# A change to a kernel

A Trainium2 kernel in raw Bass. Each change is traced through the code before it is run; then its result is given, and at the end why.

## The reference

~~~python
import numpy as np
import jax
import jax.numpy as jnp
def _softmax(x, axis=-1):
    return jax.nn.softmax(x, axis=axis)
def _gelu(x):
    return jax.nn.gelu(x, approximate=True)
def _silu(x):
    return jax.nn.silu(x)
def _sigmoid(x):
    return jax.nn.sigmoid(x)
def _layernorm(x, axis=-1, eps=1e-05):
    m = jnp.mean(x, axis=axis, keepdims=True)
    v = jnp.var(x, axis=axis, keepdims=True)
    return (x - m) / jnp.sqrt(v + eps)
def _scatter_add(tgt, idx, src, axis=0):
    return tgt.at[idx].add(src)
def _segment_sum(src, seg, n):
    return jax.ops.segment_sum(src, seg, n)
kernel_name = 'mk_adaln_ffn_d1_seqx_r8_d6c93b'
def setup_inputs(seed: int=0):
    np.random.seed(seed)
    _w = jnp.asarray
    def _rec_inputs():
        import jax
        import jax.numpy as jnp
        _rk = jax.random.key(seed)
        x = -7.109e-05 + 0.9999 * jax.random.normal(jax.random.fold_in(_rk, 1), (8, 128, 128), jnp.float32)
        _lenS = 128 - jax.random.randint(jax.random.fold_in(_rk, 7), (8,), 0, max(1, 128 // 4) + 1, jnp.int32)
        _lenS2 = 128 - jax.random.randint(jax.random.fold_in(_rk, 8), (8,), 0, max(1, 128 // 4) + 1, jnp.int32)
        itok_B_0_8 = jax.random.randint(jax.random.fold_in(_rk, 11), (8,), 0, 9, jnp.int32)
        return (x, itok_B_0_8)
    x, itok_B_0_8 = _rec_inputs()
    def _L0_cond_setup():
        import jax, jax.numpy as jnp
        import numpy as np
        LN_EPS = 1e-05
        key = jax.random.key(seed)
        ks = jax.random.split(key, 8)
        B, S, H, A, L = (32, 256, 128, 32, 10)
        return {'hidden_states': jax.random.normal(ks[0], (B, S, H), dtype=jnp.float32), 'language_ids': jax.random.randint(ks[1], (B,), 0, L, dtype=jnp.int64), 'W1': jax.random.normal(ks[2], (L, H, A), dtype=jnp.float32) * (1.0 / np.sqrt(H)), 'b1': jnp.zeros((L, A), dtype=jnp.float32), 'W2': jax.random.normal(ks[3], (L, A, H), dtype=jnp.float32) * (1.0 / np.sqrt(A)), 'b2': jnp.zeros((L, H), dtype=jnp.float32), 'gamma': jnp.ones((L, H), dtype=jnp.float32), 'beta': jnp.zeros((L, H), dtype=jnp.float32)}
    _L0_cond_all = _L0_cond_setup()
    _L0_cond_in = {k: v for k, v in _L0_cond_all.items() if k in ('W1', 'b1', 'W2', 'b2', 'gamma', 'beta')}
    del _L0_cond_all
    def _L0_ffn_setup():
        import jax, jax.numpy as jnp
        import numpy as np
        S, B, D, FF, E = (128, 2, 128, 256, 8)
        key = jax.random.key(seed)
        ks = jax.random.split(key, 8)
        s = 0.02
        return {'hidden_states': jax.random.normal(ks[0], (S, B, D), dtype=jnp.float32), 'router_w': jax.random.normal(ks[1], (E, D), dtype=jnp.float32) * s, 'expert_gate': jax.random.normal(ks[2], (E, D, FF), dtype=jnp.float32) * s, 'expert_up': jax.random.normal(ks[3], (E, D, FF), dtype=jnp.float32) * s, 'expert_down': jax.random.normal(ks[4], (E, FF, D), dtype=jnp.float32) * s, 'shared_gate': jax.random.normal(ks[5], (D, FF), dtype=jnp.float32) * s, 'shared_up': jax.random.normal(ks[6], (D, FF), dtype=jnp.float32) * s, 'shared_down': jax.random.normal(ks[7], (FF, D), dtype=jnp.float32) * s}
    _L0_ffn_all = _L0_ffn_setup()
    _L0_ffn_in = {k: v for k, v in _L0_ffn_all.items() if k in ('router_w', 'expert_gate', 'expert_up', 'expert_down', 'shared_gate', 'shared_up', 'shared_down')}
    del _L0_ffn_all
    return {'x': x, 'itok_B_0_8': itok_B_0_8, 'L0_cond_W1': _L0_cond_in['W1'], 'L0_cond_b1': _L0_cond_in['b1'], 'L0_cond_W2': _L0_cond_in['W2'], 'L0_cond_b2': _L0_cond_in['b2'], 'L0_cond_gamma': _L0_cond_in['gamma'], 'L0_cond_beta': _L0_cond_in['beta'], 'L0_ffn_router_w': _L0_ffn_in['router_w'], 'L0_ffn_expert_gate': _L0_ffn_in['expert_gate'], 'L0_ffn_expert_up': _L0_ffn_in['expert_up'], 'L0_ffn_expert_down': _L0_ffn_in['expert_down'], 'L0_ffn_shared_gate': _L0_ffn_in['shared_gate'], 'L0_ffn_shared_up': _L0_ffn_in['shared_up'], 'L0_ffn_shared_down': _L0_ffn_in['shared_down']}
def reference(x, itok_B_0_8, L0_cond_W1, L0_cond_b1, L0_cond_W2, L0_cond_b2, L0_cond_gamma, L0_cond_beta, L0_ffn_router_w, L0_ffn_expert_gate, L0_ffn_expert_up, L0_ffn_expert_down, L0_ffn_shared_gate, L0_ffn_shared_up, L0_ffn_shared_down):
    import jax
    import jax.numpy as jnp
    def _L0_cond_ref(hidden_states, language_ids, W1, b1, W2, b2, gamma, beta):
        import jax, jax.numpy as jnp
        import numpy as np
        LN_EPS = 1e-05
        w1 = W1[language_ids]
        w2 = W2[language_ids]
        h = jnp.einsum('bsh,bha->bsa', hidden_states, w1) + b1[language_ids][:, None, :]
        h = jax.nn.relu(h)
        adapted = jnp.einsum('bsa,bah->bsh', h, w2) + b2[language_ids][:, None, :]
        x = hidden_states + adapted
        mean = jnp.mean(x, axis=-1, keepdims=True)
        var = jnp.mean(jnp.square(x - mean), axis=-1, keepdims=True)
        normed = (x - mean) * jax.lax.rsqrt(var + LN_EPS)
        return normed * gamma[language_ids][:, None, :] + beta[language_ids][:, None, :]
    def _L0_ffn_ref(hidden_states, router_w, expert_gate, expert_up, expert_down, shared_gate, shared_up, shared_down):
        import jax, jax.numpy as jnp
        import numpy as np
        S, B, D, FF, E = (128, 2, 128, 256, 8)
        seq, bs, d = hidden_states.shape
        n_experts = expert_gate.shape[0]
        x = hidden_states.reshape(-1, d)
        logits = jnp.einsum('td,ed->te', x, router_w)
        top_logit = jnp.max(logits, axis=-1)
        top_idx = jnp.argmax(logits, axis=-1)
        score = jax.nn.sigmoid(top_logit)
        onehot = jax.nn.one_hot(top_idx, n_experts, dtype=x.dtype)
        xs = x * score[:, None]
        g = jnp.einsum('td,edf->etf', xs, expert_gate)
        u = jnp.einsum('td,edf->etf', xs, expert_up)
        h = jax.nn.silu(g) * u
        eo = jnp.einsum('etf,efd->etd', h, expert_down)
        moe_out = jnp.einsum('te,etd->td', onehot, eo)
        sh = jax.nn.silu(x @ shared_gate) * (x @ shared_up) @ shared_down
        return (moe_out + sh).reshape(seq, bs, d)
    x = x + _L0_ffn_ref(_L0_cond_ref(x, itok_B_0_8, L0_cond_W1, L0_cond_b1, L0_cond_W2, L0_cond_b2, L0_cond_gamma, L0_cond_beta), L0_ffn_router_w, L0_ffn_expert_gate, L0_ffn_expert_up, L0_ffn_expert_down, L0_ffn_shared_gate, L0_ffn_shared_up, L0_ffn_shared_down)
    return x
_drawn_inputs = setup_inputs
def setup_inputs(seed=0):
    import zlib
    import numpy as np
    out = dict(_drawn_inputs(seed))
    spreads = {'L0_cond_b1': (0.0, 0.8),
     'L0_cond_b2': (0.0, 0.8),
     'L0_cond_gamma': (1.0, 0.6),
     'L0_cond_beta': (0.0, 0.8)}
    factors = {'L0_cond_W1': 8.0,
     'L0_cond_W2': 8.0,
     'L0_ffn_router_w': 8.0,
     'L0_ffn_expert_gate': 8.0,
     'L0_ffn_expert_up': 8.0,
     'L0_ffn_expert_down': 8.0,
     'L0_ffn_shared_gate': 6.311,
     'L0_ffn_shared_up': 6.285,
     'L0_ffn_shared_down': 6.283}
    for name, (base, spread) in spreads.items():
        noise = np.random.default_rng([zlib.crc32(name.encode()), seed]).standard_normal(out[name].shape)
        drawn = base * np.exp(spread * noise) if base else spread * noise
        out[name] = jnp.asarray(drawn.astype(out[name].dtype))
    for name, factor in factors.items():
        out[name] = (out[name] * factor).astype(out[name].dtype)
    return out
~~~

## The kernel

This version passes the check below. Lines that stand in the diff are not repeated here, as marked.

~~~python
from contextlib import ExitStack
import concourse.bass as bass
from concourse import mybir
from concourse.alu_op_type import AluOpType as ALU
P = 128
F32 = mybir.dt.float32
BF16 = mybir.dt.bfloat16
I32 = mybir.dt.int32
U32 = mybir.dt.uint32
ACT = mybir.ActivationFunctionType
AX_X = mybir.AxisListType.X
LN_EPS = 1e-5
def adaln_moe_kernel(nc, x, ids, w1, b1, w2, b2, gamma, beta, router_w,
                     expert_gate, expert_up, expert_down, shared_gate, shared_up, shared_down, out):
    B, S, H = x.shape
    L, _, A = w1.shape
    E, _, FF = expert_gate.shape
    K2 = FF // P
    T = B * S
    assert S == P and H == P and K2 == 2
    GROUPS = 2
    GB = B // GROUPS
    OVER = (T - P) // P
    TILES = E + OVER
    ROW = H + 1
    NO_TOKEN = 4 * T
    slots_x = nc.dram_tensor("slots_x", (TILES * P, ROW), F32, kind="Internal").ap()
    slots_r = nc.dram_tensor("slots_r", (TILES * P, H), F32, kind="Internal").ap()
    out_rows = out.rearrange("b s h -> (b s) h")
    with ExitStack() as ctx:
        def sb(name, shape, dt=F32):
            return ctx.enter_context(nc.sbuf_tensor(name, shape, dt))
        def sem(name):
            return ctx.enter_context(nc.semaphore(name))
        bank = [ctx.enter_context(nc.psum_tensor(f"bank{i}", [P, 512], F32)) for i in range(8)]
        ident = sb("ident", [P, P])
# ... lines 37 to 45 stand in the diff
        ids_sb = sb("ids_sb", [L, B], I32)
        w1_all = sb("w1_all", [P, L, A])
        w2_all = sb("w2_all", [A + 1, L, H])
        b1_rows = sb("b1_rows", [L, A])
        gamma_rows = sb("gamma_rows", [L, H])
        beta_rows = sb("beta_rows", [L, H])
        rw_rows = sb("rw_rows", [E, H])
        gu_sh = sb("gu_sh", [P, 2, FF])
        down_sh = sb("down_sh", [P, K2, H])
        gu_ex = sb("gu_ex", [P, E, 2 * FF])
        down_ex = sb("down_ex", [P, E, K2, H])
        lang_hot = sb("lang_hot", [L, B])
        params = sb("params", [P, 3 * B + E])
        w1_sel = sb("w1_sel", [P, B, A])
        xT = sb("xT", [P, B, S])
        hT = sb("hT", [A + 1, B, S])
        v = sb("v", [P, B, H])
# ... lines 63 to 68 stand in the diff
        top = sb("top", [P, B])
        score = sb("score", [P, B])
# ... lines 71 to 91 stand in the diff
        sg = sb("sg", [P, 2, 512])
        hs = sb("hs", [P, K2, T])
        r_rows = sb("r_rows", [P, B, H])
        slot_x = sb("slot_x", [P, TILES, ROW])
        slot_r = sb("slot_r", [P, TILES, H])
        exT = sb("exT", [P, 2, P])
        eg = sb("eg", [P, 2, FF])
# ... lines 99 to 105 stand in the diff
        lang_hot_done, params_ps, params_done = sem("lang_hot_done"), sem("params_ps"), sem("params_done")
        w1_sel_done, xT_ps, xT_done = sem("w1_sel_done"), sem("xT_ps"), sem("xT_done")
        hT_ps, hT_done, ad_ps, v_done = sem("hT_ps"), sem("hT_done"), sem("ad_ps"), sem("v_done")
        stats_done, mv_done, std_done, rstd_done = sem("stats_done"), sem("mv_done"), sem("std_done"), sem("rstd_done")
# ... lines 110 to 115 stand in the diff
        sg_ps, su_ps, sg_done, hs_done = sem("sg_ps"), sem("su_ps"), sem("sg_done"), sem("hs_done")
        sd_ps, r_done = sem("sd_ps"), sem("r_done")
        X_PIECES = [(0, 1), (1, 4), (4, 9), (9, TILES)]
        R_PIECES = [(0, 4), (4, TILES)]
        slot_x_in = [sem(f"slot_x_in{i}") for i in range(len(X_PIECES))]
        slot_r_in = [sem(f"slot_r_in{i}") for i in range(len(R_PIECES))]
        exT_ps, exT_done, gu_ps, eg_done = sem("exT_ps"), sem("exT_done"), sem("gu_ps"), sem("eg_done")
        eh_done, ehT_ps, ehT_done = sem("eh_done"), sem("ehT_ps"), sem("ehT_done")
        y_ps, y_done = sem("y_ps"), sem("y_done")
# ... lines 125 to 130 stand in the diff
            xr = x.rearrange("b s h -> s b h")
# ... lines 132 to 142 stand in the diff
                         empty_row[:].unsqueeze(1).to_broadcast([P, TILES, ROW])).then_inc(fill_x, 16)
            sp.dma_start(gu_sh[:, 0, :], shared_gate).then_inc(sh_in, 16)
            sp.dma_start(gu_sh[:, 1, :], shared_up).then_inc(sh_in, 16)
            sp.dma_start(down_sh[:], shared_down.rearrange("(k p) h -> p k h", p=P)).then_inc(sh_in, 16)
            sp.dma_start(slots_r.rearrange("(j p) h -> p j h", p=P),
                         empty_row[:, 0:H].unsqueeze(1).to_broadcast([P, TILES, H])).then_inc(fill_r, 16)
            sp.dma_start(gu_ex[:, :, 0:FF], expert_gate.rearrange("e d f -> d e f")).then_inc(gu_in, 16)
            sp.dma_start(gu_ex[:, :, FF:2 * FF], expert_up.rearrange("e d f -> d e f")).then_inc(gu_in, 16)
            sp.dma_start(down_ex[:], expert_down.rearrange("e (k p) h -> p e k h", p=P)).then_inc(down_in, 16)
            sp.wait_ge(x_out, 16 * B)
            for i, (a, b) in enumerate(X_PIECES):
                sp.dma_start(slot_x[:, a:b, :], slots_x[a * P:b * P, :].rearrange("(j p) w -> p j w", p=P)
                             ).then_inc(slot_x_in[i], 16)
            sp.wait_ge(r_out, 16 * B)
            for i, (a, b) in enumerate(R_PIECES):
                sp.dma_start(slot_r[:, a:b, :], slots_r[a * P:b * P, :].rearrange("(j p) h -> p j h", p=P)
                             ).then_inc(slot_r_in[i], 16)
        @block.gpsimd
        def _(pool):
            nc.gpsimd.memset(ident[:], 0.0).then_inc(pool_const, 1)
            pool.wait_ge(pool_const, 1)
            nc.gpsimd.affine_select(out=ident[:], in_=ident[:], compare_op=ALU.not_equal, fill=1.0, base=0,
# ... lines 165 to 190 stand in the diff
                pool.wait_ge(x_rows_done, b + 1)
                nc.gpsimd.indirect_dma_start(
                    out=slots_x, out_offset=bass.IndirectOffsetOnAxis(ap=slot[:, b:b + 1], axis=0),
                    in_=x_rows[:, b, :], in_offset=None).then_inc(x_out, 16)
            pool.wait_ge(fill_r, 16)
            for b in range(B):
                pool.wait_ge(r_done, b // GB + 1)
                nc.gpsimd.indirect_dma_start(
                    out=slots_r, out_offset=bass.IndirectOffsetOnAxis(ap=slot[:, b:b + 1], axis=0),
                    in_=r_rows[:, b, :], in_offset=None).then_inc(r_out, 16)
            for j in range(TILES):
                pool.wait_ge(slot_x_in[piece_of(X_PIECES, j)], 16)
                pool.wait_ge(y_done, j + 1)
                nc.gpsimd.indirect_dma_start(
                    out=out_rows,
                    out_offset=bass.IndirectOffsetOnAxis(ap=slot_x[:, j, H:H + 1].bitcast(U32), axis=0),
                    in_=y[:, j % 4, :], in_offset=None, bounds_check=T - 1, oob_is_err=False,
                ).then_inc(y_out[j % 4], 16)
            for i in range(4):
# ... lines 210 to 228 stand in the diff
                    pe.wait_ge(w1_sel_done, b + 1)
# ... lines 230 to 236 stand in the diff
                for b in range(g * GB, (g + 1) * GB):
                    pe.wait_ge(hT_done, b + 1)
# ... lines 239 to 310 stand in the diff
                pe.wait_ge(ehT_done, j + 1)
# ... lines 312 to 335 stand in the diff
                    turn_h(j - 1)
        @block.scalar
        def _(act):
# ... lines 339 to 345 stand in the diff
            act.wait_ge(params_done, 1)
            for g in range(GROUPS):
                act.wait_ge(hT_ps, g + 1)
# ... lines 349 to 424 stand in the diff
                                    ALU.is_equal).then_inc(route, 1)
            dve.wait_ge(route, 1)
            nc.vector.tensor_tensor(ranked[:], is_top[:], rev[:].unsqueeze(1).to_broadcast([P, B, E]),
                                    ALU.mult).then_inc(route, 1)
# ... lines 429 to 480 stand in the diff
                nc.vector.tensor_tensor(r_rows[:, g * GB:(g + 1) * GB, :], bank[g][:],
                                        x_tok[:, g * GB:(g + 1) * GB, :], ALU.add).then_inc(r_done, 1)
            def gated(j):
# ... lines 484 to 503 stand in the diff
                if 2 <= j < TILES + 2:
                    finish(j - 2)
                if j <= TILES:
                    h_evacuate(j - 1)
_INS = ["x", "itok_B_0_8", "L0_cond_W1", "L0_cond_b1", "L0_cond_W2", "L0_cond_b2", "L0_cond_gamma", "L0_cond_beta",
        "L0_ffn_router_w", "L0_ffn_expert_gate", "L0_ffn_expert_up", "L0_ffn_expert_down",
        "L0_ffn_shared_gate", "L0_ffn_shared_up", "L0_ffn_shared_down"]
def kernel(**inputs):
    import numpy as _np
    import concourse.bacc as _bacc
    from concourse import mybir as _mybir
    from concourse.bass_utils import run_bass_kernel_spmd as _run
    nc = _bacc.Bacc("TRN2", target_bir_lowering=False, num_devices=1)
    arrays, args = {}, []
    for name in _INS:
        a = _np.ascontiguousarray(inputs[name])
        arrays[f"in_{name}_dram"] = a
        args.append(nc.dram_tensor(f"in_{name}_dram", a.shape, _mybir.dt.from_np(a.dtype), kind="ExternalInput").ap())
    out = nc.dram_tensor("out_dram", inputs["x"].shape, _mybir.dt.float32, kind="ExternalOutput").ap()
    adaln_moe_kernel(nc, *args, out)
    r = _run(nc, [arrays], core_ids=[0])
    return r.results[0]["out_dram"]
~~~

## The check

Each version is built for the chip and then run in the instruction-level simulator with its race detector on. The run must end, and the outputs must be finite and agree with the reference within bounds. A version can fail by a data race, a semaphore race, a deadlock, NaN or inf, wrong values, a read of memory that it has not written, or a refusal by the build. The simulator fills memory that was never written with NaN and refuses most reads of bytes that still belong to an earlier tile.

## Change 1, to the kernel above

~~~diff
--- before.py
+++ after.py
@@ -37,9 +37,11 @@
         tri = sb("tri", [P, P], BF16)
         ones = sb("ones", [P, P], BF16)
         rev = sb("rev", [P, E])
-        before = sb("before", [P, E, E])
-        thresholds = sb("thresholds", [P, OVER])
-        tile_no = sb("tile_no", [P, OVER])
+        before = sb("before", [E, E], BF16)
+        behind = sb("behind", [1, E], BF16)
+        thresholds = sb("thresholds", [E, OVER])
+        bounds = sb("bounds", [1, OVER, E - 1])
+        warm = sb("warm", [P, 512], BF16)
         lang_no = sb("lang_no", [P, 1])
         empty_row = sb("empty_row", [P, ROW])
         x_tok = sb("x_tok", [P, B, H])
@@ -63,6 +65,7 @@
         stats = sb("stats", [P, B, 6])
         mv = sb("mv", [P, B, 2])
         std = sb("std", [P, B])
+        eps = sb("eps", [P, 1])
         rstd = sb("rstd", [P, B])
         z = sb("z", [P, B, H])
         nT = sb("nT", [P, B, S])
@@ -71,21 +74,18 @@
         is_top = sb("is_top", [P, B, E])
         ranked = sb("ranked", [P, B, E])
         first = sb("first", [P, B])
-        hot = sb("hot", [P, B + 1, E], BF16)
-        over_k = sb("over_k", [P, E, OVER])
-        over_n = sb("over_n", [P, E])
-        over_m = sb("over_m", [P, E, E])
-        over_at = sb("over_at", [P, E])
-        shift0 = sb("shift0", [P, E])
-        shift = sb("shift", [P, E])
-        pos1 = sb("pos1", [P, B, E])
-        pos2 = sb("pos2", [P, B, E])
-        pos3 = sb("pos3", [P, B, E])
-        rank = sb("rank", [P, B])
-        slot_f = sb("slot_f", [P, B])
+        hot = sb("hot", [P, B, E], BF16)
+        over_k = sb("over_k", [E, OVER])
+        over_n = sb("over_n", [E, 1], BF16)
+        base = sb("base", [P, B])
+        place_hot = sb("place_hot", [P, B, E])
+        place = sb("place", [P, B])
+        slot_fix = sb("slot_fix", [P, B])
+        shift_hot = sb("shift_hot", [P, B, E])
+        shift = sb("shift", [P, B])
+        shifted = sb("shifted", [P, B])
         slot = sb("slot", [P, B], U32)
-        over_end = sb("over_end", [1, E])
-        past = sb("past", [1, OVER, E])
+        past = sb("past", [1, OVER, E - 1])
         over_ex_f = sb("over_ex_f", [1, OVER])
         over_ex = sb("over_ex", [1, OVER], I32)
         x_rows = sb("x_rows", [P, B, ROW])
@@ -99,7 +99,7 @@
         eh = sb("eh", [P, 2, FF])
         ehT = sb("ehT", [P, 2, K2, P])
         y = sb("y", [P, 4, H])
-        x_in = [sem(f"x_in{i}") for i in range(4)]
+        x_in = [sem(f"x_in{i}") for i in range(3)]
         ids_in, w1_in, w2_in, par_in = sem("ids_in"), sem("w1_in"), sem("w2_in"), sem("par_in")
         sh_in, gu_in, down_in = sem("sh_in"), sem("gu_in"), sem("down_in")
         pool_const, dve_const = sem("pool_const"), sem("dve_const")
@@ -110,6 +110,7 @@
         z_done, zT_ps, nT_done = sem("z_done"), sem("zT_ps"), sem("nT_done")
         logits_ps, top_done, score_done = sem("logits_ps"), sem("top_done"), sem("score_done")
         route, hot_done, pos_ps, pos_read = sem("route"), sem("hot_done"), sem("pos_ps"), sem("pos_read")
+        count_ps, over_n_done, shift_ps, warm_set = sem("count_ps"), sem("over_n_done"), sem("shift_ps"), sem("warm_set")
         slot_done, over_ex_done = sem("slot_done"), sem("over_ex_done")
         n_ps, x_rows_done = sem("n_ps"), sem("x_rows_done")
         fill_x, fill_r, x_out, r_out = sem("fill_x"), sem("fill_r"), sem("x_out"), sem("r_out")
@@ -125,6 +126,11 @@
         y_out = [sem(f"y_out{i}") for i in range(4)]
         def piece_of(pieces, j):
             return next(i for i, (a, b) in enumerate(pieces) if a <= j < b)
+        EX_X, EX_GU, EX_H, EX_Y = (2, 5), (0, 1), (4, 7), (3, 6)
+        SH_BANKS = [(0, 1), (4, 7)]
+        def load_languages(engine):
+            row = ids.rearrange("(a b) -> a b", a=1)
+            return [engine.value_load(row[0:1, b:b + 1], min_val=0, max_val=L - 1) for b in range(B)]
         block = ctx.enter_context(nc.Block())
         @block.sync
         def _(sp):
@@ -132,11 +138,10 @@
             sp.dma_start(x_tok[:, 0:2, :], xr[:, 0:2, :]).then_inc(x_in[0], 16)
             sp.dma_start(ids_sb[:], ids.rearrange("(a b) -> a b", a=1).to_broadcast([L, B])).then_inc(ids_in, 16)
             sp.dma_start(w1_all[:], w1.rearrange("l h a -> h l a")).then_inc(w1_in, 16)
-            sp.dma_start(x_tok[:, 4:6, :], xr[:, 4:6, :]).then_inc(x_in[2], 16)
+            sp.dma_start(x_tok[:, 4:8, :], xr[:, 4:8, :]).then_inc(x_in[2], 16)
             sp.dma_start(w2_all[A:A + 1, :, :], b2.rearrange("(a l) h -> a l h", a=1)).then_inc(w2_in, 16)
             sp.dma_start(gamma_rows[:], gamma).then_inc(par_in, 16)
             sp.dma_start(beta_rows[:], beta).then_inc(par_in, 16)
-            sp.dma_start(b1_rows[:], b1).then_inc(par_in, 16)
             sp.dma_start(rw_rows[:], router_w).then_inc(par_in, 16)
             sp.wait_ge(dve_const, 2)
             sp.dma_start(slots_x.rearrange("(j p) w -> p j w", p=P),
@@ -165,26 +170,27 @@
                                     pattern=[[-1, P]], channel_multiplier=1).then_inc(pool_const, 1)
             nc.gpsimd.iota(lang_no[:], [[0, 1]], base=0, channel_multiplier=1,
                            allow_small_or_imprecise_dtypes=True).then_inc(pool_const, 1)
-            pool.wait_ge(ids_in, 16)
-            lang = [nc.gpsimd.value_load(ids_sb[0:1, b:b + 1], min_val=0, max_val=L - 1) for b in range(B)]
+            lang = load_languages(pool)
             pool.wait_ge(w1_in, 16)
             for b in range(B):
                 nc.gpsimd.tensor_copy(w1_sel[:, b:b + 1, :], w1_all[:, bass.ds(lang[b], 1), :]).then_inc(w1_sel_done, 1)
             nc.gpsimd.memset(tri[:], 1.0).then_inc(pool_const, 1)
-            nc.gpsimd.memset(before[:], 1.0).then_inc(pool_const, 1)
+            nc.gpsimd.memset(before[:], float(P)).then_inc(pool_const, 1)
             pool.wait_ge(pool_const, 5)
             nc.gpsimd.affine_select(out=tri[:], in_=tri[:], compare_op=ALU.is_gt, fill=0.0, base=0,
                                     pattern=[[1, P]], channel_multiplier=-1).then_inc(pool_const, 1)
             nc.gpsimd.affine_select(out=before[:], in_=before[:], compare_op=ALU.is_gt, fill=0.0, base=0,
-                                    pattern=[[1, E], [-1, E]], channel_multiplier=0).then_inc(pool_const, 1)
+                                    pattern=[[1, E]], channel_multiplier=-1).then_inc(pool_const, 1)
             nc.gpsimd.iota(rev[:], [[-1, E]], base=E, channel_multiplier=0,
+                           allow_small_or_imprecise_dtypes=True).then_inc(pool_const, 1)
+            nc.gpsimd.iota(behind[:], [[-P, E]], base=P * (E - 1), channel_multiplier=0,
                            allow_small_or_imprecise_dtypes=True).then_inc(pool_const, 1)
             nc.gpsimd.iota(thresholds[:], [[P, OVER]], base=P, channel_multiplier=0,
                            allow_small_or_imprecise_dtypes=True).then_inc(pool_const, 1)
-            nc.gpsimd.iota(tile_no[:], [[1, OVER]], base=0, channel_multiplier=0,
+            nc.gpsimd.iota(bounds[:], [[P, OVER], [-P, E - 1]], base=P * (E - 2), channel_multiplier=0,
                            allow_small_or_imprecise_dtypes=True).then_inc(pool_const, 1)
             nc.gpsimd.iota(x_rows[:, :, H].bitcast(I32), [[P, B]], base=0, channel_multiplier=1).then_inc(pool_const, 1)
-            pool.wait_ge(pool_const, 11)
+            pool.wait_ge(pool_const, 12)
             pool.wait_ge(fill_x, 16)
             pool.wait_ge(slot_done, 1)
             for b in range(B):
@@ -210,19 +216,20 @@
                 pool.wait_ge(y_out[i], 16 * len(range(i, TILES, 4)))
         @block.tensor
         def _(pe):
+            def keep_warm(n):
+                for _ in range(n):
+                    nc.tensor.matmul(bank[7][:], warm[:, 0:P], warm[:], start=True, stop=True)
+            pe.wait_ge(warm_set, 1)
+            keep_warm(6)
             pe.wait_ge(pool_const, 2)
             for g in range(GROUPS):
                 for b in range(g * GB, (g + 1) * GB):
-                    if b % 2 == 0:
+                    if b in (0, 2, 4):
                         pe.wait_ge(x_in[b // 2], 16)
                     last = nc.tensor.transpose(bank[g][:, (b % GB) * S:(b % GB + 1) * S], x_tok[:, b, :], ident[:])
                 last.then_inc(xT_ps, 1)
-            pe.wait_ge(par_in, 64)
-            pe.wait_ge(lang_hot_done, 1)
-            nc.tensor.matmul(bank[7][:, 0:B], gamma_rows[:], lang_hot[:], start=True, stop=True)
-            nc.tensor.matmul(bank[7][:, B:2 * B], beta_rows[:], lang_hot[:], start=True, stop=True)
-            nc.tensor.matmul(bank[7][0:A, 2 * B:3 * B], b1_rows[:], lang_hot[:], start=True, stop=True)
-            nc.tensor.transpose(bank[7][:, 3 * B:3 * B + E], rw_rows[:], ident[0:E, 0:E]).then_inc(params_ps, 1)
+                if g == 0:
+                    keep_warm(3)
             for g in range(GROUPS):
                 pe.wait_ge(xT_done, g + 1)
                 for b in range(g * GB, (g + 1) * GB):
@@ -230,7 +237,14 @@
                     last = nc.tensor.matmul(bank[2 + g][0:A, (b % GB) * S:(b % GB + 1) * S], w1_sel[:, b, :],
                                             xT[:, b, :], start=True, stop=True)
                 last.then_inc(hT_ps, 1)
-            lang = [nc.tensor.value_load(ids_sb[0:1, b:b + 1], min_val=0, max_val=L - 1) for b in range(B)]
+                if g == 0:
+                    pe.wait_ge(par_in, 64)
+                    pe.wait_ge(lang_hot_done, 1)
+                    nc.tensor.matmul(bank[6][0:A, 2 * B:3 * B], b1_rows[:], lang_hot[:], start=True, stop=True)
+                    nc.tensor.matmul(bank[6][:, 0:B], gamma_rows[:], lang_hot[:], start=True, stop=True)
+                    nc.tensor.matmul(bank[6][:, B:2 * B], beta_rows[:], lang_hot[:], start=True, stop=True)
+                    nc.tensor.transpose(bank[6][:, 3 * B:3 * B + E], rw_rows[:], ident[0:E, 0:E]).then_inc(params_ps, 1)
+            lang = load_languages(pe)
             pe.wait_ge(w2_in, 32)
             pe.wait_ge(dve_const, 1)
             for g in range(GROUPS):
@@ -239,72 +253,74 @@
                     last = nc.tensor.matmul(bank[4 + g][:, (b % GB) * H:(b % GB + 1) * H], hT[:, b, :],
                                             w2_all[:, bass.ds(lang[b], 1), :], start=True, stop=True)
                 last.then_inc(ad_ps, 1)
-            pe.wait_ge(params_done, 1)
+            keep_warm(8)
             for g in range(GROUPS):
                 for b in range(g * GB, (g + 1) * GB):
                     pe.wait_ge(z_done, b + 1)
-                    last = nc.tensor.transpose(bank[6 + g][:, (b % GB) * S:(b % GB + 1) * S], z[:, b, :], ident[:])
+                    last = nc.tensor.transpose(bank[g][:, (b % GB) * S:(b % GB + 1) * S], z[:, b, :], ident[:])
                 last.then_inc(zT_ps, 1)
+                keep_warm(5)
             for b in range(B):
                 pe.wait_ge(nT_done, b + 1)
-                last = nc.tensor.matmul(bank[0][:, b * E:(b + 1) * E], nT[:, b, :], params[:, 3 * B:3 * B + E],
+                last = nc.tensor.matmul(bank[2][:, b * E:(b + 1) * E], nT[:, b, :], params[:, 3 * B:3 * B + E],
                                         start=True, stop=True)
             last.then_inc(logits_ps, 1)
             for g in range(GROUPS):
                 for b in range(g * GB, (g + 1) * GB):
-                    last = nc.tensor.transpose(bank[1 + g][:, (b % GB) * H:(b % GB + 1) * H], nT[:, b, :], ident[:])
+                    last = nc.tensor.transpose(bank[3 + 3 * g][:, (b % GB) * H:(b % GB + 1) * H], nT[:, b, :], ident[:])
                 last.then_inc(n_ps, 1)
-            def places():
-                pe.wait_ge(pool_const, 6)
-                pe.wait_ge(dve_const, 4)
-                pe.wait_ge(hot_done, 1)
-                nc.tensor.matmul(bank[3][:, 0:(B + 1) * E], tri[:], hot[:], start=True, stop=False,
-                                 skip_group_check=True)
-                for b in range(B):
-                    last = nc.tensor.matmul(bank[3][:, (b + 1) * E:(B + 1) * E], ones[:],
-                                            hot[:, b:b + 1, :].to_broadcast([P, B - b, E]),
-                                            start=False, stop=(b == B - 1), skip_group_check=True)
-                last.then_inc(pos_ps, 1)
+            pe.wait_ge(pool_const, 12)
+            pe.wait_ge(dve_const, 3)
+            pe.wait_ge(hot_done, 1)
+            for b in range(B):
+                last = nc.tensor.matmul(bank[7][0:E, 0:1], hot[:, b, :], ones[:, 0:1], start=(b == 0), stop=(b == B - 1))
+            last.then_inc(count_ps, 1)
+            nc.tensor.matmul(bank[2][:, 0:B * E], tri[:], hot[:], start=True, stop=False, skip_group_check=True)
+            for b in range(B - 1):
+                last = nc.tensor.matmul(bank[2][:, (b + 1) * E:B * E], ones[:],
+                                        hot[:, b:b + 1, :].to_broadcast([P, B - 1 - b, E]),
+                                        start=False, stop=(b == B - 2), skip_group_check=True)
+            last.then_inc(pos_ps, 1)
+            nc.tensor.matmul(bank[5][:, 0:E], ones[0:1, :], behind[:], start=True, stop=False)
+            pe.wait_ge(over_n_done, 1)
+            nc.tensor.matmul(bank[5][:, 0:E], over_n[:].to_broadcast([E, P]), before[:],
+                             start=False, stop=True).then_inc(shift_ps, 1)
             pe.wait_ge(sh_in, 48)
             for s in range(GROUPS):
                 for k in range(K2):
                     i = s * K2 + k
                     if i >= 2:
                         pe.wait_ge(hs_done, i - 1)
-                    nc.tensor.matmul(bank[4 + 2 * k][:], gu_sh[:, 0, k * P:(k + 1) * P],
-                                     nT[:, s * GB:(s + 1) * GB, :], start=True, stop=True).then_inc(sg_ps, 1)
-                    if i == 0:
-                        places()
-                    nc.tensor.matmul(bank[5 + 2 * k][:], gu_sh[:, 1, k * P:(k + 1) * P],
-                                     nT[:, s * GB:(s + 1) * GB, :], start=True, stop=True).then_inc(su_ps, 1)
+                    for u in range(2):
+                        nc.tensor.matmul(bank[SH_BANKS[k][u]][:], gu_sh[:, u, k * P:(k + 1) * P],
+                                         nT[:, s * GB:(s + 1) * GB, :], start=True, stop=True
+                                         ).then_inc(su_ps if u else sg_ps, 1)
             for g in range(GROUPS):
                 pe.wait_ge(hs_done, K2 * (g + 1))
-                if g == 0:
-                    pe.wait_ge(top_done, 1)
-                    pe.wait_ge(route, 1)
-                pe.wait_ge(x_rows_done, GB * (g + 1) if g == 0 else B)
+                pe.wait_ge(x_rows_done, GB * (g + 1))
                 for b in range(g * GB, (g + 1) * GB):
                     for k in range(K2):
-                        last = nc.tensor.matmul(bank[g][:, (b % GB) * H:(b % GB + 1) * H], hs[:, k, b * S:(b + 1) * S],
-                                                down_sh[:, k, :], start=(k == 0), stop=(k == K2 - 1))
+                        last = nc.tensor.matmul(bank[3 + 3 * g][:, (b % GB) * H:(b % GB + 1) * H],
+                                                hs[:, k, b * S:(b + 1) * S], down_sh[:, k, :],
+                                                start=(k == 0), stop=(k == K2 - 1))
                 last.then_inc(sd_ps, 1)
             def turn_x(j):
                 pe.wait_ge(slot_x_in[piece_of(X_PIECES, j)], 16)
                 if j >= 2:
                     pe.wait_ge(exT_done, j - 1)
-                nc.tensor.transpose(bank[2 + j % 2][:, 0:P], slot_x[:, j, 0:H], ident[:]).then_inc(exT_ps, 1)
+                nc.tensor.transpose(bank[EX_X[j % 2]][:, 0:P], slot_x[:, j, 0:H], ident[:]).then_inc(exT_ps, 1)
             def gate_up(j, e):
                 pe.wait_ge(exT_done, j + 1)
                 if j >= 2:
                     pe.wait_ge(eh_done, j - 1)
-                nc.tensor.matmul(bank[4 + j % 2][:], exT[:, j % 2, :], gu_ex[:, bass.ds(e, 1), :],
+                nc.tensor.matmul(bank[EX_GU[j % 2]][:], exT[:, j % 2, :], gu_ex[:, bass.ds(e, 1), :],
                                  start=True, stop=True).then_inc(gu_ps, 1)
             def turn_h(j):
                 pe.wait_ge(eh_done, j + 1)
                 if j >= 2:
                     pe.wait_ge(ehT_done, j - 1)
                 for k in range(K2):
-                    last = nc.tensor.transpose(bank[6 + j % 2][:, k * P:(k + 1) * P], eh[:, j % 2, k * P:(k + 1) * P],
+                    last = nc.tensor.transpose(bank[EX_H[j % 2]][:, k * P:(k + 1) * P], eh[:, j % 2, k * P:(k + 1) * P],
                                                ident[:])
                 last.then_inc(ehT_ps, 1)
             def down(j, e):
@@ -312,24 +328,22 @@
                 if j >= 2:
                     pe.wait_ge(y_done, j - 1)
                 for k in range(K2):
-                    last = nc.tensor.matmul(bank[j % 2][:, 0:H], ehT[:, j % 2, k, :], down_ex[:, bass.ds(e, 1), k, :],
+                    last = nc.tensor.matmul(bank[EX_Y[j % 2]][:, 0:H], ehT[:, j % 2, k, :], down_ex[:, bass.ds(e, 1), k, :],
                                             start=(k == 0), stop=(k == K2 - 1))
                 last.then_inc(y_ps, 1)
             expert = list(range(E))
             pe.wait_ge(over_ex_done, 1)
             expert += [nc.tensor.value_load(over_ex[0:1, i:i + 1], min_val=0, max_val=E - 1) for i in range(OVER)]
-            pe.wait_ge(x_rows_done, B)
-            pe.wait_ge(pos_read, 1)
             turn_x(0)
             pe.wait_ge(gu_in, 32)
             pe.wait_ge(down_in, 16)
             pe.wait_ge(hs_done, K2 * GROUPS)
             pe.wait_ge(r_done, GROUPS)
             for j in range(TILES + 2):
+                if j + 1 < TILES:
+                    turn_x(j + 1)
                 if j < TILES:
                     gate_up(j, expert[j])
-                if j + 1 < TILES:
-                    turn_x(j + 1)
                 if 2 <= j:
                     down(j - 2, expert[j - 2])
                 if 1 <= j <= TILES:
@@ -339,7 +353,9 @@
             xr = x.rearrange("b s h -> s b h")
             act.dma_start(x_tok[:, 2:4, :], xr[:, 2:4, :]).then_inc(x_in[1], 16)
             act.dma_start(w2_all[0:A, :, :], w2.rearrange("l a h -> a l h")).then_inc(w2_in, 16)
-            act.dma_start(x_tok[:, 6:8, :], xr[:, 6:8, :]).then_inc(x_in[3], 16)
+            act.dma_start(b1_rows[:], b1).then_inc(par_in, 16)
+            act.wait_ge(warm_set, 2)
+            nc.scalar.activation(std[:, 0:1], eps[:], ACT.Sqrt)
             for g in range(GROUPS):
                 act.wait_ge(xT_ps, g + 1)
                 nc.scalar.activation(xT[:, g * GB:(g + 1) * GB, :], bank[g][:], ACT.Copy).then_inc(xT_done, 1)
@@ -349,76 +365,82 @@
                 for b in range(g * GB, (g + 1) * GB):
                     nc.scalar.activation(hT[0:A, b, :], bank[2 + g][0:A, (b % GB) * S:(b % GB + 1) * S], ACT.Relu,
                                          bias=params[0:A, 2 * B + b:2 * B + b + 1]).then_inc(hT_done, 1)
+            act.wait_ge(params_done, 2)
             for g in range(GROUPS):
                 act.wait_ge(mv_done, (g + 1) * GB)
-                nc.scalar.activation(std[:, g * GB:(g + 1) * GB], mv[:, g * GB:(g + 1) * GB, 1], ACT.Sqrt
+                nc.scalar.activation(std[:, g * GB:(g + 1) * GB], mv[:, g * GB:(g + 1) * GB, 1], ACT.Sqrt, bias=eps[:]
                                      ).then_inc(std_done, 1)
-            for g in range(GROUPS):
                 act.wait_ge(zT_ps, g + 1)
                 for b in range(g * GB, (g + 1) * GB):
-                    nc.scalar.activation(nT[:, b, :], bank[6 + g][:, (b % GB) * S:(b % GB + 1) * S], ACT.Identity,
+                    nc.scalar.activation(nT[:, b, :], bank[g][:, (b % GB) * S:(b % GB + 1) * S], ACT.Identity,
                                          scale=params[:, b:b + 1], bias=params[:, B + b:B + b + 1]).then_inc(nT_done, 1)
             act.wait_ge(top_done, 1)
             nc.scalar.activation(score[:], top[:], ACT.Sigmoid).then_inc(score_done, 1)
             act.wait_ge(score_done, 1)
             for b in range(B):
                 act.wait_ge(n_ps, b // GB + 1)
-                nc.scalar.activation(x_rows[:, b, 0:H], bank[1 + b // GB][:, (b % GB) * H:(b % GB + 1) * H], ACT.Copy,
+                nc.scalar.activation(x_rows[:, b, 0:H], bank[3 + 3 * (b // GB)][:, (b % GB) * H:(b % GB + 1) * H], ACT.Copy,
                                      scale=score[:, b:b + 1]).then_inc(x_rows_done, 1)
             for i in range(GROUPS * K2):
                 act.wait_ge(sg_ps, i + 1)
                 if i >= 2:
                     act.wait_ge(hs_done, i - 1)
-                nc.scalar.activation(sg[:, i % 2, :], bank[4 + 2 * (i % K2)][:], ACT.Silu).then_inc(sg_done, 1)
+                nc.scalar.activation(sg[:, i % 2, :], bank[SH_BANKS[i % K2][0]][:], ACT.Silu).then_inc(sg_done, 1)
             def x_evacuate(j):
                 act.wait_ge(exT_ps, j + 1)
                 if j >= 2:
                     act.wait_ge(gu_ps, j - 1)
-                nc.scalar.activation(exT[:, j % 2, :], bank[2 + j % 2][:, 0:P], ACT.Copy).then_inc(exT_done, 1)
+                nc.scalar.activation(exT[:, j % 2, :], bank[EX_X[j % 2]][:, 0:P], ACT.Copy).then_inc(exT_done, 1)
             x_evacuate(0)
             for j in range(TILES):
                 act.wait_ge(gu_ps, j + 1)
                 if j >= 2:
                     act.wait_ge(eh_done, j - 1)
-                nc.scalar.activation(eg[:, j % 2, :], bank[4 + j % 2][:, 0:FF], ACT.Silu).then_inc(eg_done, 1)
+                nc.scalar.activation(eg[:, j % 2, :], bank[EX_GU[j % 2]][:, 0:FF], ACT.Silu).then_inc(eg_done, 1)
                 if j + 1 < TILES:
                     x_evacuate(j + 1)
         @block.vector
         def _(dve):
+            nc.vector.memset(warm[:], 0.0).then_inc(warm_set, 1)
+            nc.vector.memset(eps[:], LN_EPS).then_inc(warm_set, 1)
             nc.vector.memset(hT[A:A + 1, :, :], 1.0).then_inc(dve_const, 1)
             nc.vector.memset(empty_row[:, 0:H], 0.0)
             nc.vector.memset(empty_row[:, H:ROW].bitcast(I32), NO_TOKEN).then_inc(dve_const, 1)
             nc.vector.memset(ones[:], 1.0).then_inc(dve_const, 1)
-            nc.vector.memset(hot[:, B, :], 0.0).then_inc(dve_const, 1)
             dve.wait_ge(ids_in, 16)
             dve.wait_ge(pool_const, 3)
             nc.vector.tensor_scalar(lang_hot[:], ids_sb[:], lang_no[0:L, :], None, ALU.is_equal).then_inc(lang_hot_done, 1)
             dve.wait_ge(params_ps, 1)
-            nc.vector.tensor_copy(params[:, 0:2 * B], bank[7][:, 0:2 * B])
-            nc.vector.tensor_copy(params[0:A, 2 * B:3 * B], bank[7][0:A, 2 * B:3 * B])
-            nc.vector.tensor_copy(params[:, 3 * B:3 * B + E], bank[7][:, 3 * B:3 * B + E]).then_inc(params_done, 1)
-            for g in range(GROUPS):
+            nc.vector.tensor_copy(params[0:A, 2 * B:3 * B], bank[6][0:A, 2 * B:3 * B]).then_inc(params_done, 1)
+            nc.vector.tensor_copy(params[:, 0:2 * B], bank[6][:, 0:2 * B])
+            nc.vector.tensor_copy(params[:, 3 * B:3 * B + E], bank[6][:, 3 * B:3 * B + E]).then_inc(params_done, 1)
+            def add_x(g):
                 dve.wait_ge(ad_ps, g + 1)
                 nc.vector.tensor_tensor(v[:, g * GB:(g + 1) * GB, :], bank[4 + g][:],
                                         x_tok[:, g * GB:(g + 1) * GB, :], ALU.add).then_inc(v_done, 1)
+            def statistics(g):
                 dve.wait_ge(v_done, g + 1)
                 for b in range(g * GB, (g + 1) * GB):
                     nc.vector.bn_stats(stats[:, b, :], v[:, b, :]).then_inc(stats_done, 1)
                 for b in range(g * GB, (g + 1) * GB):
                     dve.wait_ge(stats_done, b + 1)
-                    nc.vector.bn_aggr(mv[:, b, :], stats[:, b, :]).then_inc(rstd_done, 1)
-                dve.wait_ge(rstd_done, GB * (g + 1) + g)
-                nc.vector.tensor_scalar(mv[:, g * GB:(g + 1) * GB, 1], mv[:, g * GB:(g + 1) * GB, 1], LN_EPS, None,
-                                        ALU.add).then_inc(mv_done, GB)
+                    nc.vector.bn_aggr(mv[:, b, :], stats[:, b, :]).then_inc(mv_done, 1)
+            def normalize(g):
                 dve.wait_ge(std_done, g + 1)
                 nc.vector.reciprocal(rstd[:, g * GB:(g + 1) * GB], std[:, g * GB:(g + 1) * GB]).then_inc(rstd_done, 1)
-                dve.wait_ge(rstd_done, (GB + 1) * (g + 1))
+                dve.wait_ge(rstd_done, g + 1)
                 for b in range(g * GB, (g + 1) * GB):
                     nc.vector.tensor_scalar(z[:, b, :], v[:, b, :], mv[:, b, 0:1], rstd[:, b:b + 1],
                                             ALU.subtract, ALU.mult).then_inc(z_done, 1)
+            add_x(0)
+            statistics(0)
+            add_x(1)
+            normalize(0)
+            statistics(1)
+            normalize(1)
             dve.wait_ge(logits_ps, 1)
-            dve.wait_ge(pool_const, 10)
-            logits = bank[0][:, 0:B * E].rearrange("p (b e) -> p b e", b=B)
+            dve.wait_ge(pool_const, 12)
+            logits = bank[2][:, 0:B * E].rearrange("p (b e) -> p b e", b=B)
             nc.vector.tensor_reduce(top[:], logits, AX_X, ALU.max).then_inc(top_done, 1)
             dve.wait_ge(top_done, 1)
             nc.vector.tensor_tensor(is_top[:], logits, top[:].unsqueeze(2).to_broadcast([P, B, E]),
@@ -429,52 +451,41 @@
             dve.wait_ge(route, 2)
             nc.vector.tensor_reduce(first[:], ranked[:], AX_X, ALU.max).then_inc(route, 1)
             dve.wait_ge(route, 3)
-            nc.vector.tensor_tensor(hot[:, 0:B, :], ranked[:], first[:].unsqueeze(2).to_broadcast([P, B, E]),
+            nc.vector.tensor_tensor(hot[:], ranked[:], first[:].unsqueeze(2).to_broadcast([P, B, E]),
                                     ALU.is_equal).then_inc(hot_done, 1)
+            nc.vector.tensor_scalar(base[:], first[:], -float(P), float(P * E), ALU.mult, ALU.add).then_inc(route, 1)
+            dve.wait_ge(count_ps, 1)
+            nc.vector.tensor_scalar(over_k[:], thresholds[:], bank[7][0:E, 0:1], None, ALU.is_lt, ALU.add,
+                                    accum_out=over_n[:]).then_inc(over_n_done, 1)
             dve.wait_ge(pos_ps, 1)
-            count = bank[3][:, B * E:(B + 1) * E]
-            nc.vector.tensor_tensor(over_k[:], count.unsqueeze(2).to_broadcast([P, E, OVER]),
-                                    thresholds[:].unsqueeze(1).to_broadcast([P, E, OVER]), ALU.is_gt).then_inc(route, 1)
-            dve.wait_ge(route, 4)
-            nc.vector.tensor_reduce(over_n[:], over_k[:], AX_X, ALU.add).then_inc(route, 1)
+            dve.wait_ge(hot_done, 1)
+            before_me = bank[2][:, 0:B * E].rearrange("p (b e) -> p b e", b=B)
+            nc.vector.tensor_tensor(place_hot[:], before_me, hot[:], ALU.mult).then_inc(pos_read, 1)
+            dve.wait_ge(pos_read, 1)
+            nc.vector.tensor_reduce(place[:], place_hot[:], AX_X, ALU.add).then_inc(route, 1)
+            dve.wait_ge(shift_ps, 1)
+            nc.vector.tensor_tensor(shift_hot[:], hot[:], bank[5][:, 0:E].unsqueeze(1).to_broadcast([P, B, E]),
+                                    ALU.mult).then_inc(route, 1)
             dve.wait_ge(route, 5)
-            nc.vector.tensor_tensor(over_m[:], before[:], over_n[:].unsqueeze(1).to_broadcast([P, E, E]),
-                                    ALU.mult).then_inc(route, 1)
+            nc.vector.tensor_tensor(slot_fix[:], place[:], base[:], ALU.add).then_inc(route, 1)
             dve.wait_ge(route, 6)
-            nc.vector.tensor_reduce(over_at[:], over_m[:], AX_X, ALU.add).then_inc(route, 1)
-            dve.wait_ge(route, 7)
-            nc.vector.tensor_tensor(shift0[:], over_at[:], rev[:], ALU.add).then_inc(route, 1)
+            nc.vector.tensor_reduce(shift[:], shift_hot[:], AX_X, ALU.add).then_inc(route, 1)
             dve.wait_ge(route, 8)
-            nc.vector.tensor_scalar(shift[:], shift0[:], -1.0, float(P), ALU.add, ALU.mult).then_inc(route, 1)
+            nc.vector.scalar_tensor_tensor(out=shifted[:], in0=place[:], scalar=float(P), in1=shift[:],
+                                           op0=ALU.is_ge, op1=ALU.mult).then_inc(route, 1)
             dve.wait_ge(route, 9)
-            place = bank[3][:, 0:B * E].rearrange("p (b e) -> p b e", b=B)
-            nc.vector.scalar_tensor_tensor(out=pos1[:], in0=place, scalar=float(P) - 0.5,
-                                           in1=shift[:].unsqueeze(1).to_broadcast([P, B, E]),
-                                           op0=ALU.is_gt, op1=ALU.mult).then_inc(route, 1)
+            nc.vector.tensor_tensor(slot[:], slot_fix[:], shifted[:], ALU.add).then_inc(slot_done, 1)
+            nc.vector.tensor_tensor(past[:], bank[5][0:1, 1:E].unsqueeze(1).to_broadcast([1, OVER, E - 1]), bounds[:],
+                                    ALU.is_le).then_inc(route, 1)
             dve.wait_ge(route, 10)
-            nc.vector.tensor_tensor(pos2[:], pos1[:], place, ALU.add).then_inc(pos_read, 1)
-            dve.wait_ge(pos_read, 1)
-            nc.vector.tensor_tensor(pos3[:], pos2[:], hot[:, 0:B, :], ALU.mult).then_inc(route, 1)
+            nc.vector.tensor_reduce(over_ex_f[:], past[:], AX_X, ALU.add).then_inc(route, 1)
             dve.wait_ge(route, 11)
-            nc.vector.tensor_reduce(rank[:], pos3[:], AX_X, ALU.add).then_inc(route, 1)
-            dve.wait_ge(route, 12)
-            nc.vector.scalar_tensor_tensor(out=slot_f[:], in0=first[:], scalar=-float(P), in1=rank[:],
-                                           op0=ALU.mult, op1=ALU.add).then_inc(route, 1)
-            dve.wait_ge(route, 13)
-            nc.vector.tensor_scalar(slot[:], slot_f[:], float(P * E), None, ALU.add).then_inc(slot_done, 1)
-            nc.vector.tensor_tensor(over_end[:], over_at[0:1, :], over_n[0:1, :], ALU.add).then_inc(route, 1)
-            dve.wait_ge(route, 14)
-            nc.vector.tensor_tensor(past[:], tile_no[0:1, :].unsqueeze(2).to_broadcast([1, OVER, E]),
-                                    over_end[:].unsqueeze(1).to_broadcast([1, OVER, E]), ALU.is_ge).then_inc(route, 1)
-            dve.wait_ge(route, 15)
-            nc.vector.tensor_reduce(over_ex_f[:], past[:], AX_X, ALU.add).then_inc(route, 1)
-            dve.wait_ge(route, 16)
-            nc.vector.tensor_scalar(over_ex[:], over_ex_f[:], float(E - 1), None, ALU.min).then_inc(over_ex_done, 1)
+            nc.vector.tensor_copy(over_ex[:], over_ex_f[:]).then_inc(over_ex_done, 1)
             for i in range(GROUPS * K2):
                 s, k = i // K2, i % K2
                 dve.wait_ge(sg_done, i + 1)
                 dve.wait_ge(su_ps, i + 1)
-                nc.vector.tensor_tensor(hs[:, k, s * 512:(s + 1) * 512], sg[:, i % 2, :], bank[5 + 2 * k][:],
+                nc.vector.tensor_tensor(hs[:, k, s * 512:(s + 1) * 512], sg[:, i % 2, :], bank[SH_BANKS[k][1]][:],
                                         ALU.mult).then_inc(hs_done, 1)
             for g in range(GROUPS):
                 dve.wait_ge(sd_ps, g + 1)
@@ -484,20 +495,20 @@
                 dve.wait_ge(eg_done, j + 1)
                 if j >= 2:
                     dve.wait_ge(ehT_ps, j - 1)
-                nc.vector.tensor_tensor(eh[:, j % 2, :], eg[:, j % 2, :], bank[4 + j % 2][:, FF:2 * FF],
+                nc.vector.tensor_tensor(eh[:, j % 2, :], eg[:, j % 2, :], bank[EX_GU[j % 2]][:, FF:2 * FF],
                                         ALU.mult).then_inc(eh_done, 1)
             def finish(j):
                 dve.wait_ge(y_ps, j + 1)
                 dve.wait_ge(slot_r_in[piece_of(R_PIECES, j)], 16)
                 if j >= 4:
                     dve.wait_ge(y_out[j % 4], 16 * (j // 4))
-                nc.vector.tensor_tensor(y[:, j % 4, :], bank[j % 2][:, 0:H], slot_r[:, j, :],
+                nc.vector.tensor_tensor(y[:, j % 4, :], bank[EX_Y[j % 2]][:, 0:H], slot_r[:, j, :],
                                         ALU.add).then_inc(y_done, 1)
             def h_evacuate(j):
                 dve.wait_ge(ehT_ps, j + 1)
                 if j >= 2:
                     dve.wait_ge(y_ps, j - 1)
-                nc.vector.tensor_copy(ehT[:, j % 2, :, :], bank[6 + j % 2][:, 0:FF]).then_inc(ehT_done, 1)
+                nc.vector.tensor_copy(ehT[:, j % 2, :, :], bank[EX_H[j % 2]][:, 0:FF]).then_inc(ehT_done, 1)
             for j in range(1, TILES + 3):
                 if j <= TILES:
                     gated(j - 1)
~~~

### Trace

1. Hunks in diff order.
 - Allocations: `before` becomes [E,E] BF16; `behind`, `bounds`, `warm`, `eps` are new; the routing scratch changes; `over_n` becomes BF16 [E,1]; `hot` loses its extra row.
 - Semaphores: `x_in` goes from 4 to 3; `count_ps`, `over_n_done`, `shift_ps`, `warm_set` are added. Bank tables `EX_*` and `SH_BANKS` and `load_languages` are added.
 - SP: one DMA loads `x_tok[:, 4:8]`; `b1` moves to the ACT queue.
 - Pool: new iotas, wait of 12.
 - PE: warm-up matmuls, params to bank 6, zT to banks 0/1, logits to 2, token rows to 3/6, count to 7, positions to 2, shift to 5, shared gate/up to 0/1 and 4/7, shared down to 3/6, expert banks by table.
 - ACT and DVE: matching reads, eps as a Sqrt bias, new routing arithmetic, reordered statistics.

2. Input counts. `x_in` waits occur for b in (0, 2, 4), indices 0, 1, 2; index 2 covers 4:8. `par_in` gets gamma, beta, router on SP and b1 on ACT: 4 × 16 = 64, the PE wait. `load_languages` now reads `ids` in DRAM, an input, so the removed `ids_in` wait guarded bytes that are no longer read there; DVE still waits `ids_in` for `ids_sb`.

3. Pool constants. ident 1, select 2, `lang_no` 3, tri 4, before 5, tri select 6, before select 7, rev 8, behind 9, thresholds 10, bounds 11, x_rows 12. The three waits of 12 match, so every new constant is written before use. `warm` and `eps` are set by `warm_set` 1 and 2, and PE waits 1, ACT waits 2.

4. Routing arithmetic, with E = 8, OVER = 7. `before[p,e]` is 128 where e > p; `behind[e]` is 128·(7−e). The bank 5 sum is 128·(7−e+over_at[e]), equal to the old shift. `thresholds < count` summed gives the old over count. `base` = 1024 − 128·(8−e) = 128·e. `bounds[i,m]` = 128·(6+i−m), compared against shift[m+1] = 128·(6−m+over_at[m+1]), gives over_at[m+1] ≤ i; the sum over 7 columns is at most 7, so the removed `min` is not needed. All bf16 values here are small integers or multiples of 128 up to 896, exact. Is `accum_out` into BF16 `over_n` refused? The values reach at most 7; the Trainium skill does not say, so it remains a small build risk.

5. `route` counts. is_top 1, ranked 2, first 3, base 4, place 5, shift_hot 6, slot_fix 7, shift 8, shifted 9, past 10, over_ex_f 11. Each wait (5 before slot_fix, 6 before shift, 8, 9, 10, 11) covers its producer, all increments coming from DVE's strict FIFO queue. `place_hot` is closed by `pos_read`.

6. Early bank reuse. Bank 6 holds params, then token rows of g = 1. PE lost `params_done`; does anything order it? ACT waits `params_done` 2 before `nT`, and PE waits `nT_done` 8, so the DVE copies precede. Banks 0/1 for zT follow `xT_done`; bank 2 for logits follows all `hT_done`; positions overwrite the logits after `hot_done`, which follows both logits reads. Bank 5 for shift follows the `v` read through `z_done`. Bank 7's warm-up results have no reader, and the count matmuls follow in PE order; the shared write to bank 7 comes after `over_n_done`.

7. Statistics order. ACT waits `mv_done` 4, writes `std`, waits `zT_ps` 1; DVE's `normalize(0)` needs only `std_done` 1 and then runs `statistics(1)`. PE's second group waits `z_done` 8, which `normalize(1)` reaches after `std_done` 2. There is no cycle.

8. Shared gate/up. i = 0 uses banks 0 and 1, i = 1 uses 4 and 7, i = 2 uses 0 and 1 after `hs_done` 1, i = 3 uses 4 and 7 after `hs_done` 2. ACT reads `SH_BANKS[i % K2][0]` and DVE `SH_BANKS[k][1]`, so producers and readers agree.

9. Shared down. PE now writes `bank[3 + 3 * g][:, ...]` with `hs` and `down_sh`, then `last.then_inc(sd_ps, 1)`. Its waits `x_rows_done` 4 and 8 free banks 3 and 6. Who reads them? DVE waits `dve.wait_ge(sd_ps, g + 1)`, the last context line of its hunk. The following statement lies between hunks, old lines 481 to 483, and is printed in the kernel: `nc.vector.tensor_tensor(r_rows[:, g * GB:(g + 1) * GB, :], bank[g][:], x_tok[...], ALU.add)`. No hunk touches it. For g = 0 it reads bank 0, for g = 1 bank 1.

10. Contents at that read. The last writer of bank 0 is the gate matmul of i = 2 (s = 1, k = 0), of bank 1 its up matmul; both precede `sd_ps` in PE order. The next writer, `gate_up(0)`, waits `r_done` 2. So the read is ordered, of written finite data, and involves no race: `r_rows` receives a raw gate or up projection of tokens 512 to 1023, transposed in meaning (FF on partitions), plus `x_tok`. Banks 3 and 6 are never read for the shared result; the expert `down` overwrites them.

11. Reach of the error. `r_rows` is scattered to `slots_r`, loaded as `slot_r`, and added in `finish` to every output row. The shared weights are scaled by about 6.3, so gate and up values are around unit size where the shared output belongs; every token is wrong well beyond rounding.

12. Expert loop. `turn_x(1)` now precedes `gate_up(0)`: it writes bank 5, whose shift reads ended before `over_ex_done`; `turn_x(j+1)` needs `exT_done` j, already due from `x_evacuate(j-1)`, so j = 7 or j = 13 does not block. Expert tables are used alike by PE, ACT and DVE: (2,5), (0,1), (4,7), (3,6).

13. Weighing. The stale `bank[g]` read is certain on every schedule and gives finite but wrong output. A build refusal over the BF16 accumulator would come earlier but nothing printed supports it. The forecast is a run that ends with values off the reference.

Verdict before the run: it gives wrong values (chance of passing: 3 in 100).

### Result

The version gave wrong values.

~~~text
output 0 (8, 128, 128): relative error 4.688e-01 (under 2e-2 is asked for); farthest at (2, 101, 20): -69.47792053222656 for 1.5923718214035034
~~~

## Trying a fix

Step 9 found this fault: the add into `r_rows` still reads `bank[g]`, while the shared down result now lands in `bank[3 + 3 * g]`. The 4.688e-01 against 2e-2 is the error step 11 expects from it. The read must name the bank that PE fills before `sd_ps`.

~~~diff
--- before.py
+++ after.py
@@ -490,5 +490,5 @@
             for g in range(GROUPS):
                 dve.wait_ge(sd_ps, g + 1)
-                nc.vector.tensor_tensor(r_rows[:, g * GB:(g + 1) * GB, :], bank[g][:],
+                nc.vector.tensor_tensor(r_rows[:, g * GB:(g + 1) * GB, :], bank[3 + 3 * g][:],
                                         x_tok[:, g * GB:(g + 1) * GB, :], ALU.add).then_inc(r_done, 1)
             def gated(j):
~~~

DVE will read banks 3 and 6 after `sd_ps` 1 and 2, each attached to the last down matmul of its group. The next writers, the expert `down` and its bank table `EX_Y`, come after PE's wait for `r_done` 2, so no new race appears. No count or space changes. The remaining risk is a second fault in the routing arithmetic, such as the BF16 accumulator, that the wrong values hid; it looks small. Chance of passing: 93 in 100.

The patched version passed the check.

The pass confirms that the bank named in the `r_rows` add was the fault on which the check failed; the patched version was not run on a chip. The patch cures it, adds no wait and gives up no part of the change. PE's write could instead return to `bank[g]`, but group 0 would then also have to wait until ACT has read the i = 2 gate product in bank 0, which `sg_done` 3 shows.

## Why change 1 failed

A semaphore orders a read behind a write, but the operand alone says which bank is read. The rule comes from the code: the matmul group and its reader must name the same bank. Before the change both named `bank[g]`, so the `sd_ps` wait was enough.

A chip would compute the same wrong sum, since the operand itself names the wrong bank; this was not run on a chip.

The trace in hindsight. The forecast before the run was right. Steps 9 and 10 decided it, and both hold: the moved writer was set against the untouched reader, and the last writers of banks 0 and 1 were then named. Step 4 left a doubt over the BF16 `accum_out`; the failing version ran to values and the patched version keeps that line and passes, so this build accepts it. Step 11's size of gate and up values was an estimate, and the message does not test it.

To carry over. When a change moves a matmul's output to other PSUM banks, find every reader of that result, including statements that no hunk touches, and check that each names the new bank: a leftover read of a bank that holds other finite data, if the semaphores still order it, gives finite wrong values and no race.
